# A change to a kernel

A Trainium2 kernel in Tile for eight cores. Each change is traced through the code before it is run; then its result is given, and at the end why.

## The inputs

From the reference program:

~~~python
kernel_name = 'mk_sandwich_d1_jaxref_r8_681cf9'
_drawn_inputs = setup_float32
def setup_float32(seed: int=0):
    np.random.seed(seed)
    _w = jnp.asarray
    def _L0_attn_setup():
        import jax, jax.numpy as jnp
        import numpy as np
        H = 16
        NB = 64
        NH = 6
        key = jax.random.key(0)
        k = jax.random.split(key, 6)
        E = 128
        B, S = (2, 256)
        return {'x': jax.random.normal(k[0], (B, S, E), jnp.float32), 'Wq': jax.random.normal(k[1], (E, E), jnp.float32) * E ** (-0.5), 'bq': jax.random.normal(k[2], (E,), jnp.float32) * 0.02, 'Wv': jax.random.normal(k[3], (E, E), jnp.float32) * E ** (-0.5), 'bv': jax.random.normal(k[4], (E,), jnp.float32) * 0.02, 'hyperplanes': jax.random.normal(k[5], (E // H + 1, NH), jnp.float32)}
    _L0_attn_in = _L0_attn_setup()
    def _L0_ffn_setup():
        import jax, jax.numpy as jnp
        import numpy as np
        D_IN, D_HID = (128, 512)
        def _ternary(key, shape):
            return jax.random.randint(key, shape, -1, 2).astype(jnp.float32)
        def _tlin(x, w, s):
            return jnp.einsum('bsi,oi->bso', x, w) * s
        key = jax.random.key(0)
        ks = jax.random.split(key, 12)
        inv = lambda fan: 1.0 / np.sqrt(fan).astype(np.float32)
        return {'x': jax.random.normal(ks[0], (4, 256, D_IN), dtype=jnp.float32), 'w1_w': _ternary(ks[1], (D_HID, D_IN)), 'w1_s': jax.random.uniform(ks[2], (D_HID,), dtype=jnp.float32) * inv(D_IN), 'w2_w': _ternary(ks[3], (D_HID, D_IN)), 'w2_s': jax.random.uniform(ks[4], (D_HID,), dtype=jnp.float32) * inv(D_IN), 'h1_w': _ternary(ks[5], (D_HID, D_HID)), 'h1_s': jax.random.uniform(ks[6], (D_HID,), dtype=jnp.float32) * inv(D_HID), 'h2_w': _ternary(ks[7], (D_HID, D_HID)), 'h2_s': jax.random.uniform(ks[8], (D_HID,), dtype=jnp.float32) * inv(D_HID), 'w3_w': _ternary(ks[9], (D_IN, D_HID)), 'w3_s': jax.random.uniform(ks[10], (D_IN,), dtype=jnp.float32) * inv(D_HID)}
    _L0_ffn_in = _L0_ffn_setup()
    _d = {'L0_attn_x': _L0_attn_in['x'], 'L0_attn_Wq': _L0_attn_in['Wq'], 'L0_attn_bq': _L0_attn_in['bq'], 'L0_attn_Wv': _L0_attn_in['Wv'], 'L0_attn_bv': _L0_attn_in['bv'], 'L0_attn_hyperplanes': _L0_attn_in['hyperplanes'], 'L0_ffn_w1_w': _L0_ffn_in['w1_w'], 'L0_ffn_w1_s': _L0_ffn_in['w1_s'], 'L0_ffn_w2_w': _L0_ffn_in['w2_w'], 'L0_ffn_w2_s': _L0_ffn_in['w2_s'], 'L0_ffn_h1_w': _L0_ffn_in['h1_w'], 'L0_ffn_h1_s': _L0_ffn_in['h1_s'], 'L0_ffn_h2_w': _L0_ffn_in['h2_w'], 'L0_ffn_h2_s': _L0_ffn_in['h2_s'], 'L0_ffn_w3_w': _L0_ffn_in['w3_w'], 'L0_ffn_w3_s': _L0_ffn_in['w3_s']}
    _x0 = _d['L0_attn_x']
    _d['L0_attn_x'] = jax.random.normal(jax.random.fold_in(jax.random.key(0), 1), (16, 512, 128), dtype=_x0.dtype)
    del _x0
    return _d
def setup_float32(seed=0):
    import zlib
    import numpy as np
    out = dict(_drawn_inputs(seed))
    spreads = {}
    factors = {'L0_attn_bv': 3.199}
    for name, (base, spread) in spreads.items():
        noise = np.random.default_rng([zlib.crc32(name.encode()), seed]).standard_normal(out[name].shape)
        drawn = base * np.exp(spread * noise) if base else spread * noise
        out[name] = jnp.asarray(drawn.astype(out[name].dtype))
    for name, factor in factors.items():
        out[name] = (out[name] * factor).astype(out[name].dtype)
    return out
def setup_inputs():
    return {k: jnp.asarray(v).astype(jnp.bfloat16) for k, v in setup_float32(0).items()}
~~~

## The kernel

This version passes the check below. Lines that stand in the diff are not repeated here, as marked.

~~~python
import math
from concourse import mybir
import concourse.bass as bass
ALU = mybir.AluOpType
AF = mybir.ActivationFunctionType
AX = mybir.AxisListType
BF = mybir.dt.bfloat16
F32 = mybir.dt.float32
NB_ = 2
NT = 4
NH = 16
EPS = 1e-5
BETA = math.sqrt(62.0 / math.sqrt(128.0))
def input_shard_spec():
    return {"L0_attn_x": (("core_a", "core_b", "hbm"), None, None)}
def kernel(tc, ins, outs):
    nc = tc.nc
    x_in = ins["L0_attn_x"]
    out = outs[0]
    from contextlib import ExitStack
    with ExitStack() as st:
        cp = st.enter_context(tc.sbuf_pool(name="const", bufs=1))
        wp = st.enter_context(tc.sbuf_pool(name="work", bufs=2))
# ... lines 24 to 142 stand in the diff
                stt = wp.tile([128, 6], F32, name=name + "st", bufs=4)
                nc.vector.bn_stats(stt[:], src(i))
                nc.vector.bn_aggr(mv[:, i], stt[:])
            rs = wp.tile([128, nt], F32, name=name + "rs")
            if use_pool:
                ve = wp.tile([128, nt], F32, name=name + "ve")
                nc.gpsimd.tensor_scalar(ve[:], mv[:, :, 1], EPS, None, ALU.add)
                nc.gpsimd.tensor_tensor(rs[:], ve[:], cst[:, 3:4].to_broadcast([128, nt]), ALU.pow)
            else:
                ln = wp.tile([128, nt], F32, name=name + "ln")
# ... lines 153 to 307 stand in the diff
            t = wp.tile([128, NT, 128], F32, name="lt")
            for i in range(NT):
                nc.vector.tensor_scalar(t[:, i], O[:, NT * b + i], mv[:, i, 0:1], rs[:, i:i + 1], ALU.subtract, ALU.mult)
            nc.gpsimd.tensor_tensor(x1[:, NT * b:NT * b + NT], t[:], x_sb[:, b], ALU.add)
            mv, rs = layernorm_stats(lambda i: x1[:, NT * b + i], NT, "l3", 2)
# ... lines 313 to 319 stand in the diff
        w1T = cp.tile([128, 4, 128], BF, name="w1T")
        w2T = cp.tile([128, 4, 128], BF, name="w2T")
        h1T = cp.tile([128, 4, 512], BF, name="h1T")
        h2T = cp.tile([128, 4, 512], BF, name="h2T")
# ... lines 324 to 344 stand in the diff
        gT = cp.tile([128, 4, NB_, 512], BF, name="ff", bufs=2)
        h1o = cp.tile([128, 4, NB_, 512], BF, name="ff", bufs=2)
        h2o = cp.tile([128, 4, NB_, 512], BF, name="ff", bufs=2)
        yo = cp.tile([128, NB_ * NT, 128], BF, name="yo")
        def ffn_a(b):
            for m in range(4):
                ps = psA()
                nc.tensor.matmul(ps[:, 0], lhsT=w1T[:, m], rhs=xn2T[:, b], start=True, stop=True)
                nc.tensor.matmul(ps[:, 1], lhsT=w2T[:, m], rhs=xn2T[:, b], start=True, stop=True)
                s = wp.tile([128, 512], BF, name="silu", bufs=3)
                nc.scalar.activation(s[:], ps[:, 0], AF.Silu, scale=sc[:, m:m + 1])
                nc.vector.scalar_tensor_tensor(gT[:, m, b], ps[:, 1], sc[:, 4 + m:5 + m], s[:], ALU.mult, ALU.mult)
        def ffn_h(src, wT, dst, sbase, b):
            for m2 in range(2):
                ps = psA()
                for mm in range(2):
                    m = 2 * m2 + mm
                    for k in range(4):
# ... lines 363 to 369 stand in the diff
                                     start=(i == 0 and k == 0), stop=(i == 3 and k == 3), skip_group_check=True)
            mv, rs = layernorm_stats(lambda i: ps[:, 128 * i:128 * i + 128], NT, "l4", 2, use_pool=True)
            t = wp.tile([128, NT, 128], F32, name="lt4")
# ... lines 373 to 385 stand in the diff
            ffn_h(gT, h1T, h1o, 8, b)
# ... lines 387 to 393 stand in the diff
            cc.wait_inc(recv, 16, acquire=[every[:]])
        ov = out[:, :, :].rearrange("(r b) (p i) e -> p r b i e", b=NB_, i=NT)
        ev = every[:].rearrange("p r (b i e) -> p r b i e", b=NB_, i=NT)
        for r in range(8):
            eng = nc.sync if r % 2 == 0 else nc.scalar
            eng.dma_start(out=ov[:, r].rearrange("p b i e -> p b (i e)"), in_=ev[:, r].rearrange("p b i e -> p b (i e)"))
~~~

## The check

Each version is built for the chip and then run in the instruction-level simulator with its race detector on. The run must end, and the outputs must be finite and agree with the reference within bounds. A version can fail by a data race, a semaphore race, a deadlock, NaN or inf, wrong values, a read of memory that it has not written, or a refusal by the build. The simulator fills memory that was never written with NaN and refuses most reads of bytes that still belong to an earlier tile. Tile gives a tile its slot at its first write; tiles of one tag take their slots in the order in which the code first writes them, while other ready work may be reordered; a deadlock over slots is found when the kernel is built.

## Change 1, to the kernel above

~~~diff
--- before.py
+++ after.py
@@ -24,119 +24,103 @@
         pp = st.enter_context(tc.psum_pool(name="ps", bufs=1))
         dp = st.enter_context(tc.tile_pool(name="dram", bufs=1, space=bass.MemoryType.DRAM))
         def psA():
-            return pp.tile([128, 2, 512], F32, name="a", bufs=3)
-        def psM(dt=F32):
-            return pp.tile([128, 512 if dt == F32 else 1024], dt, name="m", bufs=2)
+            return pp.tile([128, 2, 512], F32, name="a", bufs=2)
+        def psS(dt=F32):
+            return pp.tile([128, 512 if dt == F32 else 1024], dt, name="s", bufs=4)
         nc.scalar.preload_act_table_set("natural_log_exp_and_others")
         x_sb = cp.tile([128, NB_, NT, 128], BF, name="x_sb")
-        for b in range(NB_):
-            nc.sync.dma_start(out=x_sb[:, b], in_=x_in[b, :, :].rearrange("(p i) e -> p i e", i=NT))
         wqv = cp.tile([128, 2, 128], BF, name="wqv")
+        nc.sync.dma_start(out=x_sb[:, 0], in_=x_in[0, :, :].rearrange("(p i) e -> p i e", i=NT))
         nc.scalar.dma_start(out=wqv[:, 0], in_=ins["L0_attn_Wq"][:, :])
-        nc.scalar.dma_start(out=wqv[:, 1], in_=ins["L0_attn_Wv"][:, :])
-        brow = cp.tile([33, 256], BF, name="brow")
-        for r in (0, 32):
-            nc.gpsimd.dma_start(out=brow[r:r + 1, 0:128], in_=ins["L0_attn_bq"][:].unsqueeze(0))
-            nc.gpsimd.dma_start(out=brow[r:r + 1, 128:256], in_=ins["L0_attn_bv"][:].unsqueeze(0))
-        hy = cp.tile([128, 6], BF, name="hy")
-        nc.gpsimd.memset(hy[:], 0.0)
-        hyp = ins["L0_attn_hyperplanes"]
-        for r in range(4):
-            nc.gpsimd.dma_start(out=hy[32 * r:32 * r + 8, :], in_=hyp[0:8, :])
-            nc.gpsimd.dma_start(out=hy[32 * r + 16:32 * r + 24, :], in_=hyp[0:8, :])
-            nc.gpsimd.dma_start(out=hy[32 * r + 24:32 * r + 25, :], in_=hyp[8:9, :])
-            nc.gpsimd.dma_start(out=hy[32 * r + 25:32 * r + 26, :], in_=hyp[8:9, :])
-        w1n = cp.tile([128, 4, 128], BF, name="w1n")
-        w2n = cp.tile([128, 4, 128], BF, name="w2n")
-        h1n = cp.tile([128, 4, 512], BF, name="h1n")
-        h2n = cp.tile([128, 4, 512], BF, name="h2n")
-        w3n = cp.tile([128, 512], BF, name="w3n")
-        nc.sync.dma_start(out=w1n[:], in_=ins["L0_ffn_w1_w"][:, :].rearrange("(m p) i -> p m i", p=128))
-        nc.sync.dma_start(out=w2n[:], in_=ins["L0_ffn_w2_w"][:, :].rearrange("(m p) i -> p m i", p=128))
-        nc.sync.dma_start(out=h1n[:], in_=ins["L0_ffn_h1_w"][:, :].rearrange("(m p) i -> p m i", p=128))
-        nc.sync.dma_start(out=h2n[:], in_=ins["L0_ffn_h2_w"][:, :].rearrange("(m p) i -> p m i", p=128))
-        nc.sync.dma_start(out=w3n[:], in_=ins["L0_ffn_w3_w"][:, :])
-        sc_b = cp.tile([128, 17], BF, name="sc_b")
-        for k, n in enumerate(("w1_s", "w2_s", "h1_s", "h2_s")):
-            nc.scalar.dma_start(out=sc_b[:, 4 * k:4 * k + 4], in_=ins["L0_ffn_" + n][:].rearrange("(m p) -> p m", p=128))
-        nc.scalar.dma_start(out=sc_b[:, 16:17], in_=ins["L0_ffn_w3_s"][:].unsqueeze(1))
-        sc = cp.tile([128, 17], F32, name="sc")
-        nc.gpsimd.tensor_copy(sc[:], sc_b[:])
+        nc.sync.dma_start(out=wqv[:, 1], in_=ins["L0_attn_Wv"][:, :])
+        hyp = cp.tile([9, 6], BF, name="hyp")
+        bqc = cp.tile([128, 1], BF, name="bqc")
+        bvB = cp.tile([128, 128], BF, name="bvB")
+        nc.scalar.dma_start(out=hyp[:], in_=ins["L0_attn_hyperplanes"][:, :])
+        nc.sync.dma_start(out=bqc[:], in_=ins["L0_attn_bq"][:].unsqueeze(1))
+        nc.sync.dma_start(out=x_sb[:, 1], in_=x_in[1, :, :].rearrange("(p i) e -> p i e", i=NT))
+        nc.sync.dma_start(out=bvB[:], in_=ins["L0_attn_bv"][:].partition_broadcast(128))
         ident = cp.tile([128, 128], BF, name="ident")
         nc.vector.memset(ident[:], 0.0)
         nc.gpsimd.affine_select(out=ident[:], in_=ident[:], compare_op=ALU.not_equal, fill=1.0, base=0,
                                 pattern=[[-1, 128]], channel_multiplier=1)
         id4 = ident[:].rearrange("p (r k) -> p r k", r=4)
-        ones = cp.tile([128, 512], BF, name="ones")
+        idg = ident[:].rearrange("p (g r d) -> p g r d", g=4, r=4)
+        ones = cp.tile([128, 128], BF, name="ones")
         nc.vector.memset(ones[:], 1.0)
         cst = cp.tile([128, 8], F32, name="cst")
-        for col, val in ((0, EPS), (1, math.log(BETA)), (2, 0.0)):
+        for col, val in ((0, EPS), (1, math.log(BETA)), (2, 0.0), (3, -0.5)):
             nc.vector.memset(cst[:, col:col + 1], val)
-        cm = cp.tile([128, 8], F32, name="cm")
-        for j, (a, e) in enumerate(((8, 16), (16, 24), (24, 32), (25, 26))):
-            nc.vector.tensor_reduce(out=cm[:, j:j + 1], in_=id4[:, :, a:e], axis=AX.XY, op=ALU.add)
-        cL = cp.tile([128, 1], F32, name="cL")
-        cR = cp.tile([128, 1], F32, name="cR")
-        nc.vector.tensor_scalar(cL[:], cm[:, 1:2], -1.0, None, ALU.mult)
-        nc.vector.scalar_tensor_tensor(cR[:], cm[:, 0:1], -1.0, cm[:, 2:3], ALU.mult, ALU.subtract)
-        c25 = cp.tile([128, 1], F32, name="c25")
-        nc.vector.tensor_scalar(c25[:], cm[:, 3:4], -1.0, None, ALU.mult)
-        uh = cp.tile([128, 1], F32, name="uh")
-        nc.vector.tensor_scalar(uh[:], cm[:, 2:3], BETA - 1.0, 1.0, ALU.mult, ALU.add)
+        cmat = cp.tile([128, 128], BF, name="cmat")
+        nc.vector.tensor_scalar(cmat[:], ident[:], -1.0 / 128.0, None, ALU.add)
+        SelL = cp.tile([128, 2, 4, 4, 32], BF, name="SelL")
+        SelR = cp.tile([128, 2, 4, 4, 32], BF, name="SelR")
+        selm = cp.tile([16, 4, 4, 32], BF, name="selm")
         w6 = cp.tile([128, 6], BF, name="w6")
-        for n in range(6):
-            nc.vector.memset(w6[:, n:n + 1], float(2 ** n))
-        pwt = cp.tile([96, 16, 6], F32, name="pwt")
-        nc.vector.tensor_tensor(pwt[:], ident[0:96, 0:96].rearrange("p (h n) -> p h n", n=6),
-                                w6[0:96].unsqueeze(1).to_broadcast([96, 16, 6]), ALU.mult)
-        pwf = cp.tile([96, 16], F32, name="pwf")
-        nc.vector.tensor_reduce(out=pwf[:], in_=pwt[:], axis=AX.X, op=ALU.add)
+        Vp = cp.tile([128, NB_ * NT, NH, 32], BF, name="Vp")
+        bm = cp.tile([128, 16], BF, name="bm")
+        HB = cp.tile([128, 16, 6], BF, name="HB")
         pw = cp.tile([96, 16], BF, name="pw")
-        nc.vector.tensor_copy(pw[:], pwf[:])
-        hs = cp.tile([128, 6], F32, name="hs")
-        hsh = cp.tile([128, 6], BF, name="hsh")
-        hsv = cp.tile([128, 6], BF, name="hsv")
-        nc.vector.tensor_scalar(hs[:], hy[:], uh[:], None, ALU.mult)
-        nc.vector.tensor_copy(hsh[:], hs[:])
-        nc.vector.scalar_tensor_tensor(hsv[:], hsh[:], c25[:], hs[:], ALU.mult, ALU.add)
-        HB = cp.tile([128, 480], BF, name="HB")
-        nc.gpsimd.memset(HB[:], 0.0)
-        HBv = HB[:].rearrange("p (g c) -> p g c", c=120)
-        for r in range(4):
-            ps_ = slice(32 * r, 32 * r + 32)
-            nc.vector.tensor_copy(HBv[ps_, :, 6 * r:6 * r + 6],
-                                  hsv[ps_].unsqueeze(1).to_broadcast([32, 4, 6]))
-        Bg = cp.tile([128, 512], BF, name="Bg")
-        Bqv = cp.tile([128, 256], BF, name="Bqv")
-        nc.gpsimd.memset(Bg[:], 0.0)
-        nc.gpsimd.memset(Bqv[:], 0.0)
-        bf_ = cp.tile([33, 256], F32, name="bf_")
-        bh_ = cp.tile([33, 256], BF, name="bh_")
-        for r in (0, 32):
-            nc.vector.tensor_scalar(bf_[r:r + 1], brow[r:r + 1], BETA, None, ALU.mult)
-        nc.vector.tensor_copy(Bqv[0:1], bf_[0:1])
-        nc.vector.tensor_copy(bh_[32:33], bf_[32:33])
-        nc.vector.tensor_tensor(Bqv[32:33], bf_[32:33], bh_[32:33], ALU.subtract)
-        Bg4 = Bg[:].rearrange("p (h k d) -> p h k d", k=4, d=8)
-        for r in (0, 32):
-            nc.vector.tensor_copy(Bg4[r:r + 1, :, 0:3, :],
-                                  Bqv[r:r + 1, 0:128].rearrange("p (h d) -> p h d", d=8).unsqueeze(2).to_broadcast([1, 16, 3, 8]))
-        nc.vector.memset(Bg4[0:1, :, 3, :], 1.0)
-        wT_ps = psM(BF)
-        for j in range(2):
-            nc.tensor.transpose(wT_ps[:, 128 * j:128 * j + 128], wqv[:, j], ident[:])
-        wqvT = cp.tile([128, 256], BF, name="wqvT")
-        nc.vector.tensor_copy(wqvT[:], wT_ps[:, 0:256])
-        WL = cp.tile([128, 512], BF, name="WL")
-        nc.gpsimd.memset(WL[:], 0.0)
-        nc.vector.tensor_copy(WL[:].rearrange("p (h k d) -> p h k d", k=4, d=8)[:, :, 0:3, :],
-                              wqvT[:, 0:128].rearrange("p (h d) -> p h d", d=8).unsqueeze(2).to_broadcast([128, 16, 3, 8]))
-        Vp = cp.tile([128, NB_ * NT, NH, 32], BF, name="Vp")
-        nc.gpsimd.memset(Vp[:], 0.0)
-        nc.gpsimd.memset(Vp[:, :, :, 8:9], 1.0)
-        mcols = [cp.tile([128, NT, 512], BF, name="mcols%d" % b) for b in range(NB_)]
-        for b in range(NB_):
-            nc.gpsimd.memset(mcols[b][:], 0.0)
+        thr = cp.tile([96, 1], F32, name="thr")
+        bq = cp.tile([128, 1], F32, name="bq")
+        id62 = cp.tile([128, 128], BF, name="id62")
+        lones = cp.tile([128, 1], F32, name="lones")
+        selbv = cp.tile([128, 4, 4, 9], BF, name="selbv")
+        wh = cp.tile([128, 256], BF, name="wh")
+        wl = cp.tile([128, 128], BF, name="wl")
+        O = cp.tile([128, NB_ * NT, 128], F32, name="O")
+        x1 = cp.tile([128, NB_ * NT, 128], F32, name="x1")
+        def consts_w():
+            tp = psS(BF)
+            for j in range(2):
+                nc.tensor.transpose(tp[:, 128 * j:128 * j + 128], wqv[:, j], ident[:])
+            wT = wp.tile([128, 256], BF, name="wT", bufs=1)
+            nc.scalar.copy(wT[:], tp[:, 0:256])
+            ps = psS()
+            nc.tensor.matmul(ps[:, 0:256], lhsT=cmat[:], rhs=wT[:], start=True, stop=True)
+            nc.scalar.copy(wh[:], ps[:, 0:256])
+            nc.vector.tensor_tensor(wl[:], ps[:, 0:128], wh[:, 0:128], ALU.subtract)
+        def consts_a():
+            nc.vector.tensor_reduce(out=bm[:], in_=ident[:].rearrange("p (h d) -> p h d", d=8), axis=AX.X, op=ALU.add)
+            for n in range(6):
+                nc.gpsimd.memset(w6[:, n:n + 1], float(2 ** n))
+            pwt = cp.tile([96, 16, 6], BF, name="pwt")
+            nc.gpsimd.tensor_tensor(pwt[:], ident[0:96, 0:96].rearrange("p (h n) -> p h n", n=6),
+                                    w6[0:96].unsqueeze(1).to_broadcast([96, 16, 6]), ALU.mult)
+            nc.vector.tensor_reduce(out=pw[:], in_=pwt[:], axis=AX.X, op=ALU.add)
+            nc.vector.tensor_scalar(bq[:], bqc[:], BETA, None, ALU.mult)
+            nc.gpsimd.memset(SelL[:], 0.0)
+            for c in (0, 1):
+                nc.gpsimd.tensor_copy(SelL[:, 0, :, :, 8 * c:8 * c + 8], idg)
+            nc.gpsimd.tensor_copy(SelL[:, 1, :, :, 16:24], idg)
+            nc.vector.tensor_copy(lones[:], ones[:, 0:1])
+            nc.vector.tensor_reduce(out=lones[:], in_=id4[:, :, 24:25], axis=AX.XY, op=ALU.add)
+            nc.gpsimd.memset(Vp[:, 0:NT], 0.0)
+            nc.gpsimd.memset(Vp[:, 0:NT, :, 8:9], 1.0)
+            ps = psS()
+            nc.tensor.matmul(ps[:, 0:6], lhsT=ident[0:8, 0:8].unsqueeze(1).to_broadcast([8, 16, 8]), rhs=hyp[0:8, :],
+                             start=True, stop=True, skip_group_check=True)
+            nc.tensor.matmul(ps[0:96, 6:7], lhsT=hyp[0:9, :].unsqueeze(1).to_broadcast([9, 16, 6]), rhs=ident[0:9, 8:9],
+                             start=True, stop=True, skip_group_check=True)
+            nc.vector.tensor_tensor(HB[:], bm[:].unsqueeze(2).to_broadcast([128, 16, 6]),
+                                    ps[:, 0:6].unsqueeze(1).to_broadcast([128, 16, 6]), ALU.mult)
+            nc.vector.tensor_scalar(thr[:], ps[0:96, 6:7], -BETA, None, ALU.mult)
+        def consts_b():
+            nc.gpsimd.memset(SelR[:], 0.0)
+            for c in (0, 2):
+                nc.gpsimd.tensor_copy(SelR[:, 0, :, :, 8 * c:8 * c + 8], idg)
+            nc.gpsimd.tensor_copy(SelR[:, 1, :, :, 8:16], idg)
+            nc.gpsimd.memset(selm[:], 0.0)
+            nc.gpsimd.tensor_copy(selm[:, :, :, 24], ident[0:16, 0:16].rearrange("p (g r) -> p g r", g=4))
+            nc.vector.tensor_scalar(id62[:], ident[:], 1.0 / 62.0, None, ALU.mult)
+        def consts_c():
+            sb4 = selbv[:, :, :, 0:8]
+            nc.gpsimd.tensor_tensor(sb4, bvB[:].rearrange("p (g r d) -> p g r d", g=4, r=4),
+                                    id4[:, :, 8:9].unsqueeze(1).to_broadcast([128, 4, 4, 8]), ALU.mult)
+            nc.gpsimd.tensor_tensor(sb4, sb4, id4[:, :, 0:8].unsqueeze(1).to_broadcast([128, 4, 4, 8]), ALU.add)
+            nc.gpsimd.tensor_copy(selbv[:, :, :, 8], id4[:, :, 8].unsqueeze(1).to_broadcast([128, 4, 4]))
+            nc.gpsimd.memset(Vp[:, NT:], 0.0)
+            nc.gpsimd.memset(Vp[:, NT:, :, 8:9], 1.0)
         def layernorm_stats(src, nt, name, bias_col, use_pool=False):
             mv = wp.tile([128, nt, 2], F32, name=name + "mv")
             for i in range(nt):
@@ -153,155 +137,204 @@
                 nc.scalar.activation(ln[:], mv[:, :, 1], AF.Ln, bias=cst[:, 0:1])
                 nc.scalar.activation(rs[:], ln[:], AF.Exp, bias=cst[:, bias_col:bias_col + 1], scale=-0.5)
             return mv, rs
-        nc.vector.memset(cst[:, 3:4], -0.5)
-        st_b = [dict() for _ in range(NB_)]
+        st_b = [dict(L=[None] * 4, R=[None] * 4) for _ in range(NB_)]
         bk_dram = [dp.tile([16, 512], BF, name="bkd%d" % b) for b in range(NB_)]
+        def build_L(b, g, eng):
+            S = st_b[b]
+            ps = psS()
+            nc.tensor.matmul(ps[:], lhsT=SelL[:, 0, g].rearrange("p r k -> p (r k)"), rhs=S["HI"][:], start=True, stop=False)
+            nc.tensor.matmul(ps[:], lhsT=SelL[:, 1, g].rearrange("p r k -> p (r k)"), rhs=S["LO"][:], start=False, stop=True)
+            L = cp.tile([128, 512], BF, name="L_%d_%d" % (b, g))
+            if eng == 0:
+                nc.scalar.activation(L[:], ps[:], AF.Identity, bias=lones[:])
+            else:
+                nc.vector.tensor_scalar(L[:], ps[:], lones[:], None, ALU.add)
+            S["L"][g] = L
+        def build_R(b, g, eng):
+            S = st_b[b]
+            ps = psS()
+            nc.tensor.matmul(ps[:], lhsT=SelR[:, 0, g].rearrange("p r k -> p (r k)"), rhs=S["HI"][:], start=True, stop=False)
+            nc.tensor.matmul(ps[:], lhsT=SelR[:, 1, g].rearrange("p r k -> p (r k)"), rhs=S["LO"][:], start=False, stop=False)
+            nc.tensor.matmul(ps[:], lhsT=selm[:, g].rearrange("p r k -> p (r k)"), rhs=S["mrow"][:], start=False, stop=True)
+            R = cp.tile([128, 512], BF, name="R_%d_%d" % (b, g))
+            if eng == 0:
+                nc.scalar.copy(R[:], ps[:])
+            else:
+                nc.vector.tensor_copy(R[:], ps[:])
+            S["R"][g] = R
         def prep(b):
             S = st_b[b]
+            first = b == 0
             mv, rs = layernorm_stats(lambda i: x_sb[:, b, i], NT, "l1", 1)
-            xf = wp.tile([128, NT, 128], F32, name="xf")
-            for i in range(NT):
-                nc.vector.tensor_scalar(xf[:, i], x_sb[:, b, i], mv[:, i, 0:1], rs[:, i:i + 1], ALU.subtract, ALU.mult)
-            xh = wp.tile([128, NT, 128], BF, name="xh")
-            xl = wp.tile([128, NT, 128], BF, name="xl")
-            nc.scalar.copy(xh[:], xf[:])
-            nc.vector.tensor_tensor(xl[:], xf[:], xh[:], ALU.subtract)
-            tp = psM(BF)
-            for i in range(NT):
-                nc.tensor.transpose(tp[:, 128 * i:128 * i + 128], xh[:, i], ident[:])
-                nc.tensor.transpose(tp[:, 512 + 128 * i:640 + 128 * i], xl[:, i], ident[:])
-            xT = cp.tile([128, 1024], BF, name="xT%d" % b)
-            nc.scalar.copy(xT[:, 0:512], tp[:, 0:512])
-            nc.scalar.copy(xT[:, 512:1024], tp[:, 512:1024])
-            q_sb = wp.tile([128, NT, 128], BF, name="q_sb")
-            for j in range(2):
-                qv = psM()
-                qv3 = qv[:].rearrange("p (t c) -> p t c", t=2)
-                for t in range(2):
-                    i = 2 * j + t
-                    nc.tensor.matmul(qv3[:, t], lhsT=xT[:, 128 * i:128 * i + 128], rhs=wqvT[:], start=(t == 0), stop=False, skip_group_check=True)
-                    nc.tensor.matmul(qv3[:, t], lhsT=ones[:, 0:128], rhs=Bqv[:], start=False, stop=(t == 1), skip_group_check=True)
-                nc.scalar.copy(q_sb[:, 2 * j:2 * j + 2], qv3[:, :, 0:128])
-                nc.scalar.mul(Vp[:, NT * b + 2 * j:NT * b + 2 * j + 2, :, 0:8],
-                              qv3[:, :, 128:256].rearrange("p t (h d) -> p t h d", d=8), 1.0 / BETA)
-            pmx = wp.tile([128, 2, 128], BF, name="pmx")
-            qT_ = q_sb[:].rearrange("p t e -> p e t")
-            nc.vector.tensor_reduce(out=pmx[:, 0], in_=qT_, axis=AX.X, op=ALU.max)
-            nc.vector.tensor_reduce(out=pmx[:, 1], in_=qT_, axis=AX.X, op=ALU.min)
-            tq = psM(BF)
-            for j in range(2):
-                nc.tensor.transpose(tq[:, 128 * j:128 * j + 128], pmx[:, j], ident[:])
-            pm = wp.tile([128, 2], F32, name="pm")
-            nc.vector.tensor_reduce(out=pm[:, 0:1], in_=tq[:, 0:128], axis=AX.X, op=ALU.max)
-            nc.vector.tensor_reduce(out=pm[:, 1:2], in_=tq[:, 128:256], axis=AX.X, op=ALU.min)
-            d2 = wp.tile([128, 2, 128], BF, name="d2")
-            for j in range(2):
-                nc.vector.tensor_scalar(d2[:, j], ident[:], pm[:, j:j + 1], None, ALU.mult)
-            pb_ps = psM()
-            nc.tensor.matmul(pb_ps[:, 0:256], lhsT=ones[:, 0:128], rhs=d2[:], start=True, stop=True)
-            pb = wp.tile([128, 2, 128], BF, name="pb")
-            nc.scalar.copy(pb[:], pb_ps[:, 0:256].rearrange("p (j e) -> p j e", j=2))
-            t1 = wp.tile([128, NT, 128], BF, name="t1")
-            t2 = wp.tile([128, NT, 128], BF, name="t2")
-            t3 = wp.tile([128, NT, 128], BF, name="t3")
-            nc.vector.tensor_tensor(t1[:], q_sb[:], pb[:, 0].unsqueeze(1).to_broadcast([128, NT, 128]), ALU.mult)
-            nc.vector.tensor_tensor(t2[:], q_sb[:], pb[:, 1].unsqueeze(1).to_broadcast([128, NT, 128]), ALU.mult)
-            nc.gpsimd.tensor_tensor(t3[:], q_sb[:], q_sb[:], ALU.mult)
-            nc.vector.tensor_tensor(t1[:], t1[:], t2[:], ALU.max)
-            em = wp.tile([128, NT, 16], F32, name="em")
-            es = wp.tile([128, NT, 16], F32, name="es")
-            nc.vector.tensor_reduce(out=em[:], in_=t1[:].rearrange("p t (h d) -> p t h d", d=8), axis=AX.X, op=ALU.max)
-            nc.vector.tensor_reduce(out=es[:], in_=t3[:].rearrange("p t (h d) -> p t h d", d=8), axis=AX.X, op=ALU.add)
-            nc.vector.tensor_tensor(em[:], em[:], es[:], ALU.max)
-            nc.vector.tensor_scalar(mcols[b][:].rearrange("p t (h c) -> p t h c", c=32)[:, :, :, 24], em[:],
-                                    -63.0 / 62.0, -5.0, ALU.mult, ALU.add)
-            S["L"], S["R"], S["H"] = [], [], []
-            HI = []
-            P = []
-            for g in range(4):
-                if g % 2 == 0:
-                    Pa = psA()
-                Pg = Pa[:, g % 2]
-                gs = slice(128 * g, 128 * g + 128)
-                nc.tensor.matmul(Pg, lhsT=WL[:, gs], rhs=xT[:, 0:512], start=True, stop=False, skip_group_check=True)
-                nc.tensor.matmul(Pg, lhsT=WL[:, gs], rhs=xT[:, 512:1024], start=False, stop=False, skip_group_check=True)
-                nc.tensor.matmul(Pg, lhsT=Bg[:, gs], rhs=ones[:], start=False, stop=True, skip_group_check=True)
-                hi = wp.tile([128, 512], BF, name="hi", bufs=4)
-                nc.scalar.copy(hi[:], Pg)
-                h62 = cp.tile([128, 512], BF, name="h62_%d_%d" % (b, g))
-                nc.scalar.mul(h62[:], Pg, 1.0 / 62.0)
-                L = cp.tile([128, 512], BF, name="L_%d_%d" % (b, g))
-                nc.vector.scalar_tensor_tensor(L[:], hi[:], cL[:], Pg, ALU.mult, ALU.add)
-                S["L"].append(L)
-                S["H"].append(h62)
-                HI.append(hi)
-                P.append(Pg)
-            bp = psM()
-            for g in range(4):
-                nc.tensor.matmul(bp[0:96, :], lhsT=HB[:, 96 * g:96 * g + 96], rhs=S["L"][g][:], start=(g == 0), stop=(g == 3))
+            tp = psS(BF)
+            for i in range(NT):
+                nc.tensor.transpose(tp[:, 128 * i:128 * i + 128], x_sb[:, b, i], ident[:])
+            xT = wp.tile([128, 512], BF, name="xT")
+            nc.scalar.copy(xT[:], tp[:, 0:512])
+            yield
+            rsh = wp.tile([128, NT], BF, name="rsh")
+            rsl = wp.tile([128, NT], BF, name="rsl")
+            nc.vector.tensor_copy(rsh[:], rs[:])
+            nc.vector.tensor_tensor(rsl[:], rs[:], rsh[:], ALU.subtract)
+            dg = wp.tile([128, 2, NT, 128], BF, name="dg")
+            for k, r_ in enumerate((rsh, rsl)):
+                nc.vector.tensor_tensor(dg[:, k], ident[:].unsqueeze(1).to_broadcast([128, NT, 128]),
+                                        r_[:].unsqueeze(2).to_broadcast([128, NT, 128]), ALU.mult)
+            rb_ps = psS()
+            for k in range(2):
+                nc.tensor.matmul(rb_ps[:], lhsT=ones[:], rhs=dg[:, k].rearrange("p t e -> p (t e)"), start=(k == 0), stop=(k == 1))
+            rsB = wp.tile([128, 512], F32, name="rsB")
+            nc.scalar.copy(rsB[:], rb_ps[:])
+            pr = psS()
+            nc.tensor.matmul(pr[:], lhsT=wh[:, 0:128], rhs=xT[:], start=True, stop=False)
+            nc.tensor.matmul(pr[:], lhsT=wl[:], rhs=xT[:], start=False, stop=True)
+            Pf = wp.tile([128, 512], F32, name="Pf")
+            nc.vector.tensor_tensor(Pf[:], rsB[:], pr[:], ALU.mult)
+            yield
+            HI = cp.tile([128, 512], BF, name="HI%d" % b)
+            LO = cp.tile([128, 512], BF, name="LO%d" % b)
+            S["HI"], S["LO"] = HI, LO
+            nc.scalar.activation(HI[:], Pf[:], AF.Identity, bias=bq[:])
+            nc.vector.scalar_tensor_tensor(LO[:], Pf[:], bq[:], HI[:], ALU.add, ALU.subtract)
+            bp = psS()
+            nc.tensor.matmul(bp[0:96, :], lhsT=HB[:].rearrange("p h n -> p (h n)"), rhs=HI[:], start=True, stop=False)
+            nc.tensor.matmul(bp[0:96, :], lhsT=HB[:].rearrange("p h n -> p (h n)"), rhs=LO[:], start=False, stop=True)
             bits = wp.tile([96, 512], BF, name="bits")
-            nc.vector.tensor_scalar(bits[:], bp[0:96, :], 0.0, None, ALU.is_ge)
-            bk = psM()
+            nc.vector.tensor_scalar(bits[:], bp[0:96, :], thr[:], None, ALU.is_ge)
+            yield
+            bt_ps = psS()
+            for i in range(NT):
+                nc.tensor.matmul(bt_ps[:, 16 * i:16 * i + 16], lhsT=bits[:, 128 * i:128 * i + 128], rhs=pw[:], start=(i == 0), stop=(i == 3), skip_group_check=True)
+            bt = cp.tile([128, NT, 16], F32, name="bt%d" % b)
+            nc.vector.tensor_copy(bt[:], bt_ps[:, 0:64].rearrange("p (t h) -> p t h", h=16))
+            S["bt"] = bt
+            Bb = cp.tile([128, NH, 512], BF, name="Bb%d" % b)
+            S["Bb"] = Bb
+            if first:
+                for q in range(2):
+                    A = psA()
+                    for j in range(2):
+                        h = 2 * q + j
+                        nc.tensor.matmul(A[:, j], lhsT=pw[:, h:h + 1].to_broadcast([96, 128]), rhs=bits[:], start=True, stop=True)
+                    nc.scalar.copy(Bb[:, 2 * q:2 * q + 2], A[:])
+            bk = psS()
             nc.tensor.matmul(bk[0:16, :], lhsT=pw[:], rhs=bits[:], start=True, stop=True)
             bkr = wp.tile([16, 512], BF, name="bkr")
             nc.scalar.copy(bkr[:], bk[0:16, :])
             nc.sync.dma_start(out=bk_dram[b][:], in_=bkr[:])
-            Bb = cp.tile([128, NH, 512], BF, name="big", bufs=2)
-            for g in range(4):
+            for g in range(1 if first else 0, 4):
                 nc.sync.dma_start(out=Bb[:, 4 * g:4 * g + 4], in_=bk_dram[b][4 * g:4 * g + 4, :].partition_broadcast(128))
-            S["Bb"] = Bb
-            bt_ps = psM()
-            for i in range(NT):
-                nc.tensor.matmul(bt_ps[:, 16 * i:16 * i + 16], lhsT=bits[:, 128 * i:128 * i + 128], rhs=pw[:], start=(i == 0), stop=(i == 3), skip_group_check=True)
-            bt = cp.tile([128, NT, 16], F32, name="bt%d" % b)
-            nc.vector.tensor_copy(bt[:], bt_ps[:, 0:64].rearrange("p (t h) -> p t h", h=16))
-            S["bt"] = bt
-            for g in range(4):
-                for i in range(NT):
-                    nc.tensor.matmul(P[g][:, 128 * i:128 * i + 128], lhsT=mcols[b][:, i, 128 * g:128 * g + 128], rhs=ident[:],
-                                     start=False, stop=(i == 3), skip_group_check=True)
-                R = cp.tile([128, 512], BF, name="R_%d_%d" % (b, g))
-                nc.vector.scalar_tensor_tensor(R[:], HI[g][:], cR[:], P[g], ALU.mult, ALU.add)
-                S["R"].append(R)
-        O = cp.tile([128, NB_ * NT, 128], F32, name="O")
-        x1 = cp.tile([128, NB_ * NT, 128], F32, name="x1")
-        def attend(b):
+            build_L(b, 0, 1 if first else 0)
+            yield
+            pm = wp.tile([128, 2], F32, name="pm")
+            nc.vector.tensor_reduce(out=pm[:, 0:1], in_=HI[:], axis=AX.X, op=ALU.max)
+            nc.vector.tensor_reduce(out=pm[:, 1:2], in_=HI[:], axis=AX.X, op=ALU.min)
+            sq = wp.tile([128, 512], BF, name="sq")
+            nc.scalar.activation(sq[:], HI[:], AF.Square)
+            c1 = wp.tile([128, 512], BF, name="c1")
+            c2 = wp.tile([128, 512], BF, name="c2")
+            nc.vector.tensor_scalar(c1[:], HI[:], pm[:, 0:1], None, ALU.mult)
+            nc.vector.tensor_scalar(c2[:], HI[:], pm[:, 1:2], None, ALU.mult)
+            nc.vector.tensor_tensor(c1[:], c1[:], c2[:], ALU.max)
+            yield
+            ct = psS(BF)
+            es = psS()
+            for i in range(NT):
+                nc.tensor.transpose(ct[:, 128 * i:128 * i + 128], c1[:, 128 * i:128 * i + 128], ident[:])
+            for i in range(NT):
+                nc.tensor.matmul(es[:, 16 * i:16 * i + 16], lhsT=sq[:, 128 * i:128 * i + 128], rhs=bm[:], start=(i == 0), stop=(i == 3), skip_group_check=True)
+            em = wp.tile([128, NT * 16], F32, name="em")
+            nc.vector.tensor_reduce(out=em[:], in_=ct[:, 0:512].rearrange("p (k d) -> p k d", d=8), axis=AX.X, op=ALU.max)
+            nc.vector.tensor_tensor(em[:], em[:], es[:, 0:64], ALU.max)
+            mn = wp.tile([128, NT, 16], BF, name="mn")
+            nc.vector.tensor_scalar(mn[:].rearrange("p t h -> p (t h)"), em[:], -63.0 / 62.0, -5.0, ALU.mult, ALU.add)
+            set_mrow(b, mn)
+            yield
+            build_R(b, 0, 0)
+            vps = psS()
+            for i in range(NT):
+                nc.tensor.matmul(vps[:, 128 * i:128 * i + 128], lhsT=xT[:, 128 * i:128 * i + 128], rhs=wh[:, 128:256], start=(i == 0), stop=(i == 3), skip_group_check=True)
+            rsv = wp.tile([128, NT], F32, name="rsv")
+            nc.vector.tensor_scalar(rsv[:], rs[:], 1.0 / BETA, None, ALU.mult)
+            nc.vector.tensor_tensor(Vp[:, NT * b:NT * b + NT, :, 0:8], rsv[:].unsqueeze(2).unsqueeze(3).to_broadcast([128, NT, 16, 8]),
+                                    vps[:].rearrange("p (t h d) -> p t h d", t=4, d=8), ALU.mult)
+            yield
+            for g in range(1, 4):
+                build_L(b, g, 0)
+                yield
+                build_R(b, g, 0)
+                yield
+        def set_mrow(b, mn):
+            mp = psS()
+            for i in range(NT):
+                nc.tensor.matmul(mp[0:16, 128 * i:128 * i + 128], lhsT=mn[:, i], rhs=ident[:], start=(i == 0), stop=(i == 3), skip_group_check=True)
+            mrow = wp.tile([16, 512], BF, name="mrow")
+            nc.scalar.copy(mrow[:], mp[0:16, :])
+            st_b[b]["mrow"] = mrow
+        OFF = (0, 512, 896, 1152)
+        def s_step(b, g, half, i, Ms):
             S = st_b[b]
-            for g in range(4):
-                L, R, H = S["L"][g], S["R"][g], S["H"][g]
-                Es = []
-                for half in range(2):
-                    for i in range(NT):
-                        A = psA()
-                        E = wp.tile([128, 2, 512], BF, name="E", bufs=10)
-                        for j in range(2):
-                            r = 2 * half + j
-                            rr = slice(32 * r, 32 * r + 8)
-                            nc.tensor.matmul(A[:, j], lhsT=L[rr, 128 * i:128 * i + 128], rhs=H[rr, :], start=True, stop=True, skip_group_check=True)
-                        for j in range(2):
-                            h = 4 * g + 2 * half + j
-                            nc.vector.scalar_tensor_tensor(A[:, j], S["Bb"][:, h], S["bt"][:, i, h:h + 1], A[:, j], ALU.is_equal, ALU.mult)
-                        for j in range(2):
-                            r = 2 * half + j
-                            rr = slice(32 * r, 32 * r + 25)
-                            nc.tensor.matmul(A[:, j], lhsT=L[rr, 128 * i:128 * i + 128], rhs=R[rr, :], start=False, stop=True, skip_group_check=True)
-                        nc.scalar.activation(E[:], A[:], AF.Exp)
-                        Es.append(E)
-                OT = psM()
-                for i in range(NT):
-                    for r in range(4):
-                        nc.tensor.matmul(OT[32 * r:32 * r + 32, :], lhsT=Vp[:, NT * b + i, 4 * g + r, :], rhs=Es[4 * (r // 2) + i][:, r % 2],
-                                         start=(i == 0), stop=(i == NT - 1), skip_group_check=True)
-                OTs = wp.tile([128, 512], BF, name="OTs")
-                nc.scalar.copy(OTs[:], OT[:])
-                ot = psM()
-                otv = ot[:].rearrange("p (t r k) -> p t r k", t=4, r=4)
-                for i in range(NT):
-                    nc.tensor.matmul(otv[:, i, :, 0:9], lhsT=OTs[:, 128 * i:128 * i + 128], rhs=id4[:, :, 0:9], start=(i == 0), stop=(i == 3), skip_group_check=True)
-                rec = wp.tile([128, NT, 4], F32, name="rec")
-                nc.vector.reciprocal(rec[:], otv[:, :, :, 8])
-                nc.vector.tensor_tensor(O[:, NT * b:NT * b + NT, 32 * g:32 * g + 32].rearrange("p t (r d) -> p t r d", d=8),
-                                        otv[:, :, :, 0:8], rec[:].unsqueeze(3).to_broadcast([128, NT, 4, 8]), ALU.mult)
+            L = S["L"][g]
+            w = 512 - 128 * i
+            sp = []
+            for j in range(2):
+                r = 2 * half + j
+                rr = slice(32 * r, 32 * r + 8)
+                ps = psS()
+                nc.tensor.matmul(ps[:, 0:w], lhsT=L[rr, 128 * i:128 * i + 128], rhs=L[rr, 128 * i:512], start=True, stop=True)
+                sp.append(ps)
+            for j in range(2):
+                h = 4 * g + 2 * half + j
+                nc.vector.scalar_tensor_tensor(Ms[j][:, OFF[i]:OFF[i] + w], S["Bb"][:, h, 128 * i:512], S["bt"][:, i, h:h + 1], sp[j][:, 0:w],
+                                               ALU.is_equal, ALU.mult)
+        def a_step(b, g, half, i, Ms):
+            S = st_b[b]
+            L, R = S["L"][g], S["R"][g]
+            A = psA()
+            for j in range(2):
+                r = 2 * half + j
+                rr = slice(32 * r, 32 * r + 25)
+                nc.tensor.matmul(A[:, j], lhsT=L[rr, 128 * i:128 * i + 128], rhs=R[rr, :], start=True, stop=False, skip_group_check=True)
+            for j in range(2):
+                for k in range(i):
+                    o = OFF[k] + 128 * (i - k)
+                    nc.tensor.matmul(A[:, j, 128 * k:128 * k + 128], lhsT=Ms[j][:, o:o + 128], rhs=id62[:], start=False, stop=False, skip_group_check=True)
+                nc.tensor.matmul(A[:, j, 128 * i:512], lhsT=id62[:], rhs=Ms[j][:, OFF[i]:OFF[i] + 512 - 128 * i], start=False, stop=True, skip_group_check=True)
+            return A
+        def av_step(b, g, Es):
+            OT = psS()
+            for i in range(NT):
+                for r in range(4):
+                    nc.tensor.matmul(OT[32 * r:32 * r + 32, :], lhsT=Vp[:, NT * b + i, 4 * g + r, :], rhs=Es[4 * (r // 2) + i][:, r % 2],
+                                     start=(i == 0), stop=(i == NT - 1), skip_group_check=True)
+            OTs = wp.tile([128, 512], BF, name="OTs")
+            nc.scalar.copy(OTs[:], OT[:])
+            ot = psS()
+            otv = ot[:].rearrange("p (t r k) -> p t r k", t=4, r=4)
+            for i in range(NT):
+                nc.tensor.matmul(otv[:, i, :, 0:9], lhsT=OTs[:, 128 * i:128 * i + 128], rhs=selbv[:, g], start=(i == 0), stop=(i == 3), skip_group_check=True)
+            rec = wp.tile([128, NT, 4], F32, name="rec")
+            nc.vector.reciprocal(rec[:], otv[:, :, :, 8])
+            nc.vector.tensor_tensor(O[:, NT * b:NT * b + NT, 32 * g:32 * g + 32].rearrange("p t (r d) -> p t r d", d=8),
+                                    otv[:, :, :, 0:8], rec[:].unsqueeze(3).to_broadcast([128, NT, 4, 8]), ALU.mult)
+        units = [(b, g, half, i) for b in range(NB_) for g in range(4) for half in range(2) for i in range(NT)]
+        mcur = {}
+        def getM(u):
+            b, g, half, i = units[u]
+            key = (b, g, half)
+            if key not in mcur:
+                mcur[key] = [wp.tile([128, 1280], BF, name="M", bufs=6) for _ in range(2)]
+            return mcur[key]
+        def do_s(u):
+            if u < len(units):
+                s_step(*units[u], getM(u))
+        Ecur = {}
+        def do_a(u):
+            b, g, half, i = units[u]
+            A = a_step(b, g, half, i, getM(u))
+            E = wp.tile([128, 2, 512], BF, name="E", bufs=12)
+            nc.scalar.activation(E[:], A[:], AF.Exp)
+            Ecur.setdefault((b, g), []).append(E)
         xn2T = cp.tile([128, NB_, 512], BF, name="xn2T")
         def post_attn(b):
             mv, rs = layernorm_stats(lambda i: O[:, NT * b + i], NT, "l2", 2)
@@ -313,7 +346,7 @@
             xn = wp.tile([128, NT, 128], BF, name="xn2")
             for i in range(NT):
                 nc.vector.tensor_scalar(xn[:, i], x1[:, NT * b + i], mv[:, i, 0:1], rs[:, i:i + 1], ALU.subtract, ALU.mult)
-            tp = psM(BF)
+            tp = psS(BF)
             for i in range(NT):
                 nc.tensor.transpose(tp[:, 128 * i:128 * i + 128], xn[:, i], ident[:])
             nc.vector.tensor_copy(xn2T[:, b], tp[:, 0:512])
@@ -324,21 +357,24 @@
         w3T = cp.tile([128, 4, 128], BF, name="w3T")
         def prep_weights():
             nc.gpsimd.tensor_scalar(w3n[:], w3n[:], sc[:, 16:17], 1.0, ALU.mult, ALU.mult)
-            tp = psM(BF)
+            tp = psS(BF)
             for m in range(4):
                 nc.tensor.transpose(tp[:, 128 * m:128 * m + 128], w1n[:, m], ident[:])
                 nc.tensor.transpose(tp[:, 512 + 128 * m:640 + 128 * m], w2n[:, m], ident[:])
             nc.scalar.copy(w1T[:].rearrange("p m o -> p (m o)"), tp[:, 0:512])
             nc.scalar.copy(w2T[:].rearrange("p m o -> p (m o)"), tp[:, 512:1024])
+            yield
             for (src, dst) in ((h1n, h1T), (h2n, h2T)):
                 for k2 in range(2):
-                    tp = psM(BF)
+                    tp = psS(BF)
                     for kk in range(2):
                         k = 2 * k2 + kk
                         for m in range(4):
                             nc.tensor.transpose(tp[:, 512 * kk + 128 * m:512 * kk + 128 * m + 128], src[:, m, 128 * k:128 * k + 128], ident[:])
+                    yield
                     nc.scalar.copy(dst[:, 2 * k2:2 * k2 + 2].rearrange("p k o -> p (k o)"), tp[:])
-            tp = psM(BF)
+            yield
+            tp = psS(BF)
             for k in range(4):
                 nc.tensor.transpose(tp[:, 128 * k:128 * k + 128], w3n[:, 128 * k:128 * k + 128], ident[:])
             nc.scalar.copy(w3T[:].rearrange("p k o -> p (k o)"), tp[:, 0:512])
@@ -363,7 +399,7 @@
                         nc.tensor.matmul(ps[:, mm], lhsT=wT[:, k, 128 * m:128 * m + 128], rhs=src[:, k, b], start=(k == 0), stop=(k == 3))
                     nc.scalar.activation(dst[:, m, b], ps[:, mm], AF.Gelu, scale=sc[:, sbase + m:sbase + m + 1])
         def ffn_out(b):
-            ps = psM()
+            ps = psS()
             for i in range(NT):
                 for k in range(4):
                     nc.tensor.matmul(ps[:, 128 * i:128 * i + 128], lhsT=h2o[:, k, b, 128 * i:128 * i + 128], rhs=w3T[:, k],
@@ -373,13 +409,55 @@
             for i in range(NT):
                 nc.vector.tensor_scalar(t[:, i], ps[:, 128 * i:128 * i + 128], mv[:, i, 0:1], rs[:, i:i + 1], ALU.subtract, ALU.mult)
             nc.vector.tensor_tensor(yo[:, NT * b:NT * b + NT], t[:], x1[:, NT * b:NT * b + NT], ALU.add)
-        prep(0)
-        prep_weights()
-        prep(1)
-        attend(0)
-        post_attn(0)
-        attend(1)
-        post_attn(1)
+        def drain(gen):
+            for _ in gen:
+                pass
+        sc_b = cp.tile([128, 17], BF, name="sc_b")
+        sc = cp.tile([128, 17], F32, name="sc")
+        w1n = cp.tile([128, 4, 128], BF, name="w1n")
+        w2n = cp.tile([128, 4, 128], BF, name="w2n")
+        h1n = cp.tile([128, 4, 512], BF, name="h1n")
+        h2n = cp.tile([128, 4, 512], BF, name="h2n")
+        w3n = cp.tile([128, 512], BF, name="w3n")
+        def load_weights():
+            nc.sync.dma_start(out=w1n[:], in_=ins["L0_ffn_w1_w"][:, :].rearrange("(m p) i -> p m i", p=128))
+            nc.sync.dma_start(out=w2n[:], in_=ins["L0_ffn_w2_w"][:, :].rearrange("(m p) i -> p m i", p=128))
+            nc.sync.dma_start(out=h1n[:], in_=ins["L0_ffn_h1_w"][:, :].rearrange("(m p) i -> p m i", p=128))
+            nc.sync.dma_start(out=h2n[:], in_=ins["L0_ffn_h2_w"][:, :].rearrange("(m p) i -> p m i", p=128))
+            nc.sync.dma_start(out=w3n[:], in_=ins["L0_ffn_w3_w"][:, :])
+            for k, n in enumerate(("w1_s", "w2_s", "h1_s", "h2_s")):
+                nc.sync.dma_start(out=sc_b[:, 4 * k:4 * k + 4], in_=ins["L0_ffn_" + n][:].rearrange("(m p) -> p m", p=128))
+            nc.sync.dma_start(out=sc_b[:, 16:17], in_=ins["L0_ffn_w3_s"][:].unsqueeze(1))
+            nc.gpsimd.tensor_copy(sc[:], sc_b[:])
+        p0 = prep(0)
+        next(p0)
+        consts_w()
+        consts_a()
+        next(p0)
+        next(p0)
+        next(p0)
+        consts_b()
+        drain(p0)
+        consts_c()
+        load_weights()
+        p1 = prep(1)
+        pwg = prep_weights()
+        LA = 2
+        for u in range(LA):
+            do_s(u)
+        for u in range(len(units)):
+            do_s(u + LA)
+            do_a(u)
+            b, g, half, i = units[u]
+            if half == 1 and i == 3:
+                av_step(b, g, Ecur[(b, g)])
+                if g == 3:
+                    post_attn(b)
+            if b == 0 and u >= 3:
+                next(p1, None)
+            if b == 1 and u >= 36 and u % 2 == 0:
+                next(pwg, None)
+        drain(pwg)
         for b in range(NB_):
             ffn_a(b)
         for b in range(NB_):
@@ -387,7 +465,7 @@
         for b in range(NB_):
             ffn_h(h1o, h2T, h2o, 12, b)
             ffn_out(b)
-        every = cp.tile([128, 8, NB_ * NT * 128], BF, name="big", bufs=2)
+        every = cp.tile([128, 8, NB_ * NT * 128], BF, name="every")
         with tc.collective(replica_groups=[list(range(8))], shared_outs=[every[:]], sems=1) as cc:
             (recv,) = cc.sems
             inc = cc.remote_dma_broadcast_einops(every[:], yo[:].rearrange("p t e -> p (t e)"), remote_sem=recv, repeat="R p f -> S p R f")
~~~

### Trace

1. Hunks in order.
 - PSUM: tag "a" goes from 3 to 2 buffers of two banks, and "m" becomes "s" with 4 one-bank buffers.
 - Loads: biases arrive as `bqc` and `bvB`, hyperplanes as `hyp`.
 - Constants: `cmat`, `SelL`, `SelR`, `selm`, `id62`, `selbv`, `wh`, `wl`, `bm`, `pw`, `thr`, built by `consts_w/a/b/c`.
 - `prep` becomes a generator. L and R are built by selection matmuls from `HI` and `LO`.
 - Attention is split into `s_step`, `a_step`, `av_step`, with tags "M" (6) and "E" (12).
 - `prep_weights` yields, and weight loads move after `prep(0)`.
 - `Bb` gets one tile per batch, and `every` gets its own slot.

2. PSUM size. "a": 2 × 2 × 2 KiB = 4 banks. "s": 4 × 2 KiB = 4 banks. The total is 8 of 8, so it fits exactly.

3. Writers before readers. The first `next(p0)` uses only `x_sb` and `ident`. `consts_w` writes `wh` and `wl`, and `consts_a` writes `SelL`, `HB`, `thr`, `pw`, `bq`, `lones`. The second `next` reads `wh` and `wl`, the third `HB` and `thr`, and the fourth `pw`, `SelL` and `lones`. `consts_b` then writes `SelR`, `selm` and `id62` before `drain(p0)` calls `build_R`. `Vp[:, 0:NT]` is zeroed before its value write, and batch 1's part in `consts_c`, before `prep(1)`. Every name has a writer first.

4. Is batch 1 ready in time? `prep` has 13 yields. `next(p1, None)` starts at u=3, so the generator ends near u=16. Unit 32 is first touched by `do_s(32)` at u=30, when `S["L"][0]` is set. `next(pwg, None)` starts at u=36, and `drain(pwg)` finishes it before `ffn_a`.

5. L and R content. Row 32r+d of L is HI, 32r+8+d HI, 32r+16+d LO, row 24 one. R has HI, LO, HI, and `mrow` in row 24. The product over 25 rows is HI·HI + HI·LO + LO·HI + m. `s_step` uses rows 0..7, HI·HI, as intended.

6. `a_step` triangle. OFF = 0, 512, 896, 1152, so the last block ends at 1152+128 = 1280, the width of M. For i=3, k=0: o = 0+384, columns 384..511 of block row 0. `lhsT=Ms` with `id62` gives its transpose over 62. The masked score is symmetric, because L·L and equal buckets are, so the lower blocks are right. The first matmul has `start=True` over the whole bank, and the rest accumulate.

7. Two starts in one bank in `consts_a`: `ps[:, 0:6]`, then `ps[0:96, 6:7]`. The second clears bits, not data, and neither group accumulates later, so columns 0..5 survive. The Trainium skill's PSUM page states that `first_mm` clears bits only.

8. Could "M" or "E" starve? Each (b, g, half) takes two M tiles; look-ahead 2 touches at most two keys, 4 of 6. E holds 8 per group until `av_step`, below 12. `prep_weights` holds one "s" tile over a yield while `s_step` needs two; three slots remain, and the copy that releases it depends only on its own transposes. No cycle appears.

9. Reductions. The base wrote `pwf = cp.tile([96, 16], F32...)`, reduced into it with `ALU.add`, then copied to BF. Every printed add reduction there (`cm`, `pwf`, `es`) lands in F32; only max and min land in BF. The change has `tensor_reduce(out=bm[:], ... op=ALU.add)` with `bm` BF, and `tensor_reduce(out=pw[:], in_=pwt[:], ... op=ALU.add)` with `pw` BF. Values would be exact (one 1 per block, powers of two to 32). A builder check on low-precision accumulation looks at dtypes, not values, and no printed line grants an exception. The exact rule of that check is not printed, so this is a strong suspicion only.

10. SBUF, bytes per partition, "const".
 - `x_sb` 2048, `wqv` 512, five 128-wide BF tiles 1280, `SelL`+`SelR` 4096, `selm` 1024, `Vp` 8192: 17152.
 - `HB`, `selbv`, `wh`, `wl`, `pwt` 1440: 18592.
 - `O`, `x1` 8192; HI/LO 4096; `bt` 512: 31392.
 - `Bb` 2 × 16384 = 32768; L/R 16 × 1024 = 16384: 80544.
 - `xn2T` 2048; transposed weights 11264; "ff" 16384; `yo` 2048; natural weights 11264: 123552.
 - `every` 16384: 139936, plus about 300 of small tiles.

11. "work", two buffers unless stated.
 - `wT` 512, `xT` 2048, `dg` 4096, `rsB` 4096, `Pf` 4096: 14848.
 - `bits`, `bkr`, `sq`, `c1`, `c2`, `mrow`, `OTs`, `xn2` at 2048 each: 31232.
 - `em`, `mn` 768: 32000.
 - M 6 × 2560 = 15360: 47360. E 12 × 2048 = 24576: 71936.
 - `lt` 4096, `lt4` 4096, `silu` 3072: 83200, plus roughly 1000 of statistics.

12. Total: 139936 + 83200 = 223136 before small tiles, about 218 KiB. The Trainium skill's SBUF page gives 224 KiB active and about 208 KiB (212992) usable after the descriptor scratch. The excess is over 10000 bytes. Is the counting method at fault? The same sum for the old kernel gives about 205000, which fits. The growth is mainly the separate `every` (16384), M (15360) and E (+4096), less removed scratch. Nothing closes this unless the scratch is not reserved.

13. Remaining operands. `partition_broadcast` and single-column DMAs stay on sync or scalar, without a cast. No GpSimd line names PSUM, and no VectorE line takes two PSUM tensors (`Pf` uses `rsB` from SBUF). These are legal.

14. Weighing. Ordering, values and slot turnover trace clean. Two places point at the build: BF outputs of add reductions where the base kept F32, and an SBUF sum near 218 KiB against about 208 KiB. Both would be met before simulation. The forecast is a refusal by the build; the doubt is whether the scratch is reserved and how strict the accumulation check is.

Verdict before the run: the build refuses it (chance of passing: 29 in 100).

### Result

The version was refused by the build.

~~~text
ValueError: Not accumulating in float32! This might be a precision bug. Fix or silence `with nc.allow_low_precision(reason=...):`
~~~

## Trying a fix

Step 9 found this fault. The message, "Not accumulating in float32!", fits both add reductions named there: `bm` and `pw` are BF outputs. It names no tile, so both need an F32 reduction tile and a BF copy; exact small integers do not exempt either one.

~~~diff
--- before.py
+++ after.py
@@ -82,5 +82,7 @@
             nc.vector.tensor_tensor(wl[:], ps[:, 0:128], wh[:, 0:128], ALU.subtract)
         def consts_a():
-            nc.vector.tensor_reduce(out=bm[:], in_=ident[:].rearrange("p (h d) -> p h d", d=8), axis=AX.X, op=ALU.add)
+            bmf = cp.tile([128, 16], F32, name="bmf")
+            nc.vector.tensor_reduce(out=bmf[:], in_=ident[:].rearrange("p (h d) -> p h d", d=8), axis=AX.X, op=ALU.add)
+            nc.vector.tensor_copy(bm[:], bmf[:])
             for n in range(6):
                 nc.gpsimd.memset(w6[:, n:n + 1], float(2 ** n))
@@ -88,5 +90,7 @@
             nc.gpsimd.tensor_tensor(pwt[:], ident[0:96, 0:96].rearrange("p (h n) -> p h n", n=6),
                                     w6[0:96].unsqueeze(1).to_broadcast([96, 16, 6]), ALU.mult)
-            nc.vector.tensor_reduce(out=pw[:], in_=pwt[:], axis=AX.X, op=ALU.add)
+            pwf = cp.tile([96, 16], F32, name="pwf")
+            nc.vector.tensor_reduce(out=pwf[:], in_=pwt[:], axis=AX.X, op=ALU.add)
+            nc.vector.tensor_copy(pw[:], pwf[:])
             nc.vector.tensor_scalar(bq[:], bqc[:], BETA, None, ALU.mult)
             nc.gpsimd.memset(SelL[:], 0.0)
~~~

Every printed add reduction now lands in F32, and the BF copies hold 0, 1 and powers of two up to 32 exactly, so this refusal should go. The two new tiles add only 128 bytes per partition. The main risk is the SBUF total that the first message could hide: about 218 KiB against about 208 KiB if the descriptor scratch is reserved. That leaves the outcome near even. Chance of passing: 52 in 100.

The patched version was refused by the build.

~~~text
AssertionError: matmul: the stationary operand (lhsT) lowers to [[128, 8], [0, 16], [1, 8]], which must be a [K, M] pattern with exactly one free dimension (got 3 dims including the partition dim); slice or rearrange lhsT so its free dims merge (the compiler back end: "RHS AP can only have one free dimension")
~~~

### A second try, on top of the first

The first fault is gone: the builder gets past both reductions, and another fault shows. In `consts_a` the first matmul takes `ident[0:8, 0:8].unsqueeze(1).to_broadcast([8, 16, 8])` as `lhsT`. It lowers to `[[128, 8], [0, 16], [1, 8]]`: two free dims, and a step of 0 cannot merge with a step of 1. The second, `hyp[0:9, :]` broadcast to `[9, 16, 6]`, has the same slip. Both stationary operands have to be materialised and flattened; slicing alone cannot merge them. Every other printed `lhsT` has one free dim. Step 12 also stands: about 218 KiB against about 208 KiB. The separate `every` adds 16384 bytes, so that line alone is mended: it takes the slot of `Bb0`, of equal size and last read in batch 0's attention.

~~~diff
--- before.py
+++ after.py
@@ -103,7 +103,11 @@
             nc.gpsimd.memset(Vp[:, 0:NT, :, 8:9], 1.0)
             ps = psS()
-            nc.tensor.matmul(ps[:, 0:6], lhsT=ident[0:8, 0:8].unsqueeze(1).to_broadcast([8, 16, 8]), rhs=hyp[0:8, :],
+            rep8 = cp.tile([8, 16, 8], BF, name="rep8")
+            hypr = cp.tile([9, 16, 6], BF, name="hypr")
+            nc.vector.tensor_copy(rep8[:], ident[0:8, 0:8].unsqueeze(1).to_broadcast([8, 16, 8]))
+            nc.vector.tensor_copy(hypr[:], hyp[0:9, :].unsqueeze(1).to_broadcast([9, 16, 6]))
+            nc.tensor.matmul(ps[:, 0:6], lhsT=rep8[:].rearrange("p h d -> p (h d)"), rhs=hyp[0:8, :],
                              start=True, stop=True, skip_group_check=True)
-            nc.tensor.matmul(ps[0:96, 6:7], lhsT=hyp[0:9, :].unsqueeze(1).to_broadcast([9, 16, 6]), rhs=ident[0:9, 8:9],
+            nc.tensor.matmul(ps[0:96, 6:7], lhsT=hypr[:].rearrange("p h n -> p (h n)"), rhs=ident[0:9, 8:9],
                              start=True, stop=True, skip_group_check=True)
             nc.vector.tensor_tensor(HB[:], bm[:].unsqueeze(2).to_broadcast([128, 16, 6]),
@@ -470,5 +474,5 @@
             ffn_h(h1o, h2T, h2o, 12, b)
             ffn_out(b)
-        every = cp.tile([128, 8, NB_ * NT * 128], BF, name="every")
+        every = cp.tile([128, 8, NB_ * NT * 128], BF, name="Bb0")
         with tc.collective(replica_groups=[list(range(8))], shared_outs=[every[:]], sems=1) as cc:
             (recv,) = cc.sems
~~~

The copies are contiguous, so each `lhsT` merges to 128 or 96 columns with the intended values. They add 448 bytes. Sharing the slot of `Bb0` brings the sum to about 209500 bytes with the small tiles, under about 212800, and repeats the turnover that the base had under `big`. Remaining risks are another operand rule later in the build, slot starvation in the interleaved loop, and the tolerance of the hash bits. Chance of passing: 66 in 100.

The patched version passed the check.

The run confirms both fixes for the check: F32 reductions with BF copies, and flattened stationary tiles. The patch cures the faults for the check; it was not run on a chip. It costs four extra tiles, four VectorE copies and the separate slot of `every`, whose first write now waits for the last reads of `Bb0`. No run tested that hunk alone, so its need is not proven. No other printed `lhsT` needs mending.

## Why change 1 failed

An add reduction on VectorE must accumulate in float32 unless it is declared otherwise. The rule comes from the first message, read with the original kernel, whose max and min reductions into the BF tile `pmx` passed. That kernel met it by reducing into F32 tiles such as `pwf` and copying afterwards. The builder did not weigh that the sums are exact.

The second rule comes from the second message: a stationary operand must be a [K, M] pattern with exactly one free dimension. A broadcast meets it only if its free dims merge. The original kernel passed plain slices as `lhsT`. The changed `pw[:, h:h + 1].to_broadcast([96, 128])` is legal too, because it has a single free dim, of step 0.

On a chip. The build refuses this version, so no program exists and nothing reaches a chip.

The trace in hindsight. The forecast was right. Step 9 decided it, though it had to guess the check's rule. Step 1 is false for `cmat`: it is written right after `cst`, outside `consts_w/a/b/c`. Step 3 is false: the first `next(p0)` "uses only `x_sb` and `ident`"; `layernorm_stats` also reads `cst`, written earlier. Step 4 is false: "`drain(pwg)` finishes it"; `prep_weights` has 6 yields, so the seventh `next`, at u=48, ends it and `drain` finds nothing left.

The trace missed the second fault: step 13 went through the remaining operands, but not the patterns of the `lhsT` operands in `consts_a`. Step 12's 223136 bytes against about 208 KiB recounts correctly, but no run settles it. The patched version gives `every` the slot of `Bb0`, which leaves about 209500 with the small tiles. Whether a separate `every` would have run out of space: not run.

To carry over. When a change retypes the output of a `tensor_reduce` with `ALU.add` from F32 to BF, look for `nc.allow_low_precision` around it. The build refuses it otherwise, even where the sum is exact. When an `lhsT` is a broadcast, count its free dims after merging: more than one is refused too.
